# A change to a kernel

A Trainium2 kernel in raw Bass. Each change is traced through the code before it is run; then its result is given, and at the end why.

## The inputs

From the reference program:

~~~python
kernel_name = 'mk_gnn_ffn_d4_gnn_r16_c24d12'
~~~

The reference program's inputs, by name, type and shape:

~~~text
x: float32 [3125, 256]
src: int32 [53125]
dst: int32 [53125]
edge_attr_64: float32 [53125, 64]
edge_weight: float32 [53125]
L0_gnn_W: float32 [256, 256]
L0_gnn_b: float32 [256]
L0_gnn_a_src: float32 [1, 8, 32]
L0_gnn_a_trg: float32 [1, 8, 32]
L0_ffn_Wr: float32 [256, 8]
L0_ffn_br: float32 [8]
L0_ffn_W1: float32 [8, 256, 512]
L0_ffn_b1: float32 [8, 512]
L0_ffn_W2: float32 [8, 512, 256]
L0_ffn_b2: float32 [8, 256]
L0_ffn_gamma: float32 [256]
L0_ffn_beta: float32 [256]
L1_gnn_weight: float32 [256, 256]
L1_ffn_router_w1: float32 [256, 128]
L1_ffn_router_b1: float32 [128]
L1_ffn_router_w2: float32 [128, 6]
L1_ffn_router_b2: float32 [6]
L1_ffn_expert_w1: float32 [6, 256, 256]
L1_ffn_expert_b1: float32 [6, 256]
L1_ffn_expert_w2: float32 [6, 256, 256]
L1_ffn_expert_b2: float32 [6, 256]
L1_ffn_expert_w3: float32 [6, 256, 256]
L1_ffn_expert_b3: float32 [6, 256]
L2_gnn_W1: float32 [256, 256]
L2_gnn_b1: float32 [256]
L2_gnn_W2: float32 [256, 256]
L2_gnn_b2: float32 [256]
L2_gnn_W3: float32 [256, 256]
L2_gnn_b3: float32 [256]
L2_ffn_router_w: float32 [32, 256]
L2_ffn_router_b: float32 [32]
L2_ffn_W1: float32 [32, 256, 64]
L2_ffn_b1: float32 [32, 64]
L2_ffn_W2: float32 [32, 64, 256]
L2_ffn_b2: float32 [32, 256]
L3_gnn_W1: float32 [320, 256]
L3_gnn_b1: float32 [256]
L3_gnn_W2: float32 [256, 256]
L3_gnn_b2: float32 [256]
L3_gnn_Wg: float32 [320, 256]
L3_gnn_bg: float32 [256]
L3_gnn_gamma: float32 [256]
L3_gnn_beta: float32 [256]
L3_ffn_gamma: float32 [256]
L3_ffn_beta: float32 [256]
L3_ffn_Wr: float32 [256, 8]
L3_ffn_br: float32 [8]
L3_ffn_W1: float32 [8, 256, 512]
L3_ffn_b1: float32 [8, 512]
L3_ffn_W2: float32 [8, 512, 256]
L3_ffn_b2: float32 [8, 256]
~~~

## The kernel

This version passes the check below. Parts that the changes do not touch are left out, as marked.

~~~python
from contextlib import ExitStack
import concourse.bass as bass
from concourse import mybir
F32 = mybir.dt.float32
I32 = mybir.dt.int32
F32R = mybir.dt.float32r
ALU = mybir.AluOpType
ACT = mybir.ActivationFunctionType
X = mybir.AxisListType.X
RMAX = bass.bass_isa.ReduceOp.max
P = 128
NT = 25
N = P * NT
REAL = 3125
LASTP = REAL - P * (NT - 1)
EC = 128
NCH = 416
ER = 4
D = 256
KD = D // 128
RING = 5
LOT = 8
GR = 16
AL = 6
HEADS, HF = 8, 32
AROW = D + HEADS
# ... lines 27 to 42 left out
        self.sem = sem
        self.base = 0
    def at(self, n):
        return n + self.base
    def passed(self, n):
        self.base += n
# ... lines 49 to 64 left out
        self.one_hot = sig("one_hot")
        self.agg_ready = sig("agg_ready")
        self.added = sig("added")
        self.staged = sig("staged")
        self.tile_ready = sig("tile_ready")
# ... lines 70 to 74 left out
        self.relu_done = sig("relu_done")
        self.gpre_done = sig("gpre_done")
        self.gate_done = sig("gate_done")
        self.core_ready = sig("core_ready")
        self.msg_done = sig("msg_done")
# ... lines 80 to 85 left out
        self.high_kept = sig("high_kept")
        self.low_kept = sig("low_kept")
# ... lines 88 to 100 left out
        self.steps = steps
# ... lines 102 to 120 left out
def build_in(nc, io, out, ctx):
    def sb(name, shape, dt=F32, c=ctx):
        return c.enter_context(nc.sbuf_tensor(name, shape, dt))
# ... lines 124 to 140 left out
    ps = ctx.enter_context(nc.psum_tensor("ps", [128, 8, 512], F32))
# ... lines 142 to 176 left out
    t_edge = dram("t_edge", [N, 2 * D])
# ... lines 178 to 246 left out
    def normalize(tag, src, gamma=None, beta=None, to_xn=False, to_featT=False, table=None, scale=None, add_to_x=False, count=0):
        with ExitStack() as c:
# ... lines 249 to 253 left out
            with nc.Block() as block:
# ... lines 255 to 270 left out
                def _(dve):
# ... lines 272 to 316 left out
                    def add_lot(i, first):
# ... lines 318 to 324 left out
                        lot = stage[0:P, :, 0:D]
# ... lines 326 to 333 left out
                def _(act):
                    act.wait_ge(g.chain.sem, g.chain.at(PRE))
                    nc.scalar.activation(sd, var, ACT.Sqrt).then_inc(g.act_step.sem, 1)
                    def body(i, first):
                        for j in range(RING):
                            n = RING * i + j
                            if to_xn:
                                act.wait_ge(g.rows_ready.sem, g.rows_ready.at(n + 1))
                                nc.scalar.copy(xn[:, bass.ds(n, 1), :].rearrange("p a d -> p (a d)"), stage[0:P, j, 0:D]).then_inc(g.xn_copied.sem, 1)
# ... lines 343 to 376 left out
    def moments(chain, i, src):
        lot = slice(RING * i, RING * (i + 1))
# ... lines 379 to 389 left out
    def deviation(act, i, done, twice=False):
        lot = slice(RING * i, RING * (i + 1))
        grow, plus = ((1.0 + EPS) / D, eps2) if twice else (1.0 / D, eps1)
        act.wait_ge(g.var_ready.sem, g.var_ready.at(done + 1))
        nc.scalar.activation(small[:, 4, lot], small[:, 0, lot], ACT.Sqrt, bias=plus[:], scale=grow).then_inc(g.sd_ready.sem, 1)
    def scales(dve, chain, i, done, offset=True, by=None):
        lot = slice(RING * i, RING * (i + 1))
# ... lines 397 to 405 left out
    def row_of(act, t, src, lots_done):
        if t % RING == 0:
            act.wait_ge(g.scaled.sem, g.scaled.at(lots_done + 1))
        nc.scalar.activation(xn[:, t, :], src(t), ACT.Identity, bias=small[:, 6, t:t + 1], scale=small[:, 5, t:t + 1]).then_inc(g.xn_copied.sem, 1)
# ... lines 410 to 420 left out
    def turned_row(act, t, bank):
        act.wait_ge(g.turned.sem, g.turned.at(t + 1))
        nc.scalar.copy(featT[:, :, P * t:P * (t + 1)], ps[:, bank + t % 2, 0:KD * 128].rearrange("p (k t) -> p k t", k=KD)).then_inc(g.evicted.sem, 1)
    def tiles(load, turn_weights, pe_ops, dve_ops, per, sp_rows=None, feat=featT, extra=False, count=0):
# ... lines 425 to 427 left out
        with nc.Block() as block:
# ... lines 429 to 459 left out
            def _(pe):
                if NL:
                    pe.wait_ge(g.loaded.sem, g.loaded.at(16 * NL))
                for w, (d, s, rows) in enumerate(turn_weights):
                    if w >= 2:
                        pe.wait_ge(g.pe_step.sem, g.pe_step.at(w - 1))
                    nc.tensor.transpose(ps[0:128, 6 + w % 2, 0:rows], s, ident[0:rows, 0:rows]).then_inc(g.turned.sem, 1)
# ... lines 467 to 479 left out
            def _(dve):
                if NL:
                    dve.wait_ge(g.loaded.sem, g.loaded.at(16 * NL))
                for w, (d, s, rows) in enumerate(turn_weights):
                    dve.wait_ge(g.turned.sem, g.turned.at(w + 1))
                    nc.vector.tensor_copy(d, ps[0:128, 6 + w % 2, 0:rows]).then_inc(g.pe_step.sem, 1)
# ... lines 486 to 516 left out
    def begin(hst, own, shift, top, zeros, sums):
# ... lines 518 to 521 left out
        AW = AROW + HEADS
# ... lines 523 to 525 left out
        with ExitStack() as c:
# ... lines 527 to 541 left out
            rows = sb("ap_rows", [P, RING, AW], F32, c)
# ... lines 543 to 546 left out
            with nc.Block() as block:
# ... lines 548 to 573 left out
                def _(dve):
# ... lines 575 to 599 left out
                    mark(nc.vector.tensor_tensor(diff, stats[:, :, 1], stats[:, :, 4], ALU.subtract))
# ... lines 601 to 612 left out
                    link(nc.vector.tensor_tensor(part[:, 1:2], part[:, 1:2], head[:], ALU.subtract))
# ... lines 614 to 625 left out
                    def project(n):
# ... lines 627 to 631 left out
                        nc.vector.tensor_tensor(rows[:, j, :], ps[:, PB + n % 3, 0:AW], bext[:], ALU.add).then_inc(g.staged.sem, 1)
                    for n in range(NT + LAG):
                        if n < NT:
                            if n >= RING:
                                dve.wait_ge(g.turned.sem, g.turned.at(n - RING + 1))
                            nc.vector.tensor_scalar(stage[:, n % RING, 0:D], xres[:, n, :], mean[:, n:n + 1], rstd[:, n:n + 1],
                                                    ALU.subtract, ALU.mult).then_inc(g.rows_ready.sem, 1)
# ... lines 639 to 655 left out
                    nc.vector.tensor_copy(trows[:, :, HEADS:], shift[:]).then_inc(g.agg_ready.sem, 1)
                    dve.wait_ge(g.edges_in.sem, g.edges_in.at(80))
                    link(nc.vector.tensor_copy(dst_f[:], dst_i[:]))
                    mark(nc.vector.tensor_tensor(dloc[:], dst_f[:, 0, :], dst_f[:, 1, :], ALU.subtract))
# ... lines 660 to 662 left out
                def _(act):
# ... lines 664 to 672 left out
                    for k in range(KD):
                        nc.scalar.copy(by_feature(wext[:, k, 0:D]), by_head(w[:, k, :])).then_inc(g.act_step.sem, 1)
                    nc.scalar.copy(by_feature(bext[:, 0:D]), by_head(b[:])).then_inc(g.act_step.sem, 1)
                    act.wait_ge(g.chain.sem, g.chain.at(at["var"]))
                    nc.scalar.activation(sd, var, ACT.Sqrt).then_inc(g.act_step.sem, 1)
                    for n in range(NT + LAG + 1):
                        if n < NT:
                            act.wait_ge(g.turned.sem, g.turned.at(n + 1))
                            nc.scalar.copy(featT[:, :, P * n:P * (n + 1)], ps[:, n % RING, 0:KD * P].rearrange("p (k t) -> p k t", k=KD)).then_inc(g.evicted.sem, 1)
                        m = n - LAG - 1
                        if m >= 0:
                            act.wait_ge(g.staged.sem, g.staged.at(m + 1))
                            nc.scalar.copy(xn[:, m, :], rows[:, m % RING, 0:D]).then_inc(g.xn_copied.sem, 1)
                            nc.scalar.copy(hst[:, m, :], rows[:, m % RING, D:AW]).then_inc(g.xn_copied.sem, 1)
                @block.sync
                def _(sp):
# ... lines 689 to 696 left out
                    for n in range(NT):
                        j = n % RING
                        sp.wait_ge(g.staged.sem, g.staged.at(n + 1))
                        sp.dma_start(t_att[P * n:P * (n + 1), :], rows[:, j, 0:AROW]).then_inc(store[j].sem, 16)
                    sp.wait_ge(g.chain.sem, g.chain.at(at["runs"]))
                    sp.wait_ge(g.agg_ready.sem, g.agg_ready.at(1))
# ... lines 703 to 729 left out
                                pe.wait_ge(g.staged.sem, g.staged.at(m - 2))
                            for k in range(KD):
                                mm = nc.tensor.matmul(ps[:, PB + m % 3, 0:AW], featT[:, k, P * m:P * (m + 1)], wext[:, k, :], start=(k == 0), stop=(k == KD - 1))
                            mm.then_inc(g.tile_ready.sem, 1)
        g.chain.passed(count[0]), g.pe_step.passed(1), g.loaded.passed(16 * W_LOADS), g.turned.passed(NT + 1), g.targets_stored.passed(80), g.edges_in.passed(80)
        g.pool_step.passed(4), g.act_step.passed(4), g.rows_ready.passed(NT), g.evicted.passed(NT), g.tile_ready.passed(NT), g.staged.passed(NT)
# ... lines 736 to 744 stand in the diff
                                         in_offset=bass.IndirectOffsetOnAxis(ap=src_i[:, n:n + 1], axis=0)).then_inc(gath[j].sem, 16)
            if beside is not None:
                beside(n)
    def gathers_passed(ring):
        for j in range(ring):
            gath[j].passed(16 * (-(-(NCH - j) // ring)))
    def steps(eng, count, ring, parts):
        top = max(l for l, _ in parts)
        for n in range(-top, count):
            for l, f in parts:
                if 0 <= n + l < count:
                    f(n + l, (n + l) // ring, (n + l) % ring, n + l < ring)
    def att_pass(own, hst, shift, top, sums, zeros):
        LOTS = AL
        with ExitStack() as c:
            R = LOTS * ER
            rows = sb("ag_rows", [EC, R, AROW], F32, c)
            msg = sb("ag_msg", [EC, R, AROW + 1], F32, c)
            cut = Carver(featT[:].rearrange("p k n -> p (k n)"))
            hot = cut.take(128, R * EC).rearrange("p (r t) -> p r t", r=R)
# ... lines 765 to 768 left out
            high = sb("ag_high", [EC, ER, HEADS], F32, c)
            NL = NCH // ER
            EB, AB, BANKS = 0, 2, 6
            t_flat = t_dst.rearrange("p r -> (p r)")
            with nc.Block() as block:
                @block.gpsimd
                def _(pool):
                    gathers(pool, t_att, rows, R, g.msg_done)
                @block.sync
                def _(sp):
                    def body(m, i, h, first):
# ... lines 780 to 784 left out
                        for j, b in enumerate(starts(sp, nc.sync, m), ER * h):
# ... lines 786 to 795 left out
                    steps(sp, NL, LOTS, [(0, body)])
# ... lines 797 to 800 left out
                def _(dve):
                    nc.vector.memset(ps[:, AB:AB + BANKS, KD * EC:(KD + 1) * EC], 0.0).then_inc(g.added.sem, 1)
                    nc.vector.memset(msg[:, :, AROW:AROW + 1], 1.0).then_inc(g.added.sem, 1)
                    nc.vector.memset(high[:], -3e38).then_inc(g.added.sem, 1)
                    dve.wait_ge(g.added.sem, g.added.at(3))
                    def scores(m, i, h, first):
                        lot = slice(ER * h, ER * h + ER)
# ... lines 808 to 814 left out
                        nc.vector.tensor_tensor(now[:, 0], e[:, :, 0:HEADS], rows[:, lot, D:AROW], ALU.add).then_inc(g.chain.sem, 1)
# ... lines 816 to 818 left out
                        nc.vector.tensor_tensor(high[:], high[:], now[:, 1], ALU.max).then_inc(g.chain.sem, 1)
                        nc.vector.tensor_tensor(now[:, 2], now[:, 1], e[:, :, HEADS:2 * HEADS], ALU.subtract).then_inc(g.chain.sem, 1)
                    def add(m, j, b, bank):
                        n = ER * m + j
                        dve.wait_ge(g.agg_ready.sem, g.agg_ready.at(n + 1))
                        dve.wait_ge(g.added.sem, g.added.at(3 + n))
                        f = sums[:, :, bass.ds(b, EC)]
                        nc.vector.tensor_tensor(f, f, ps[:, bank, 0:(KD + 1) * EC].rearrange("p (k t) -> p k t", k=KD + 1), ALU.add).then_inc(g.added.sem, 1)
                    def bank_of(h, j):
                        return AB + (ER * h + j) % BANKS
                    def messages_and_adds(m, i, h, first):
# ... lines 830 to 832 left out
                        for j in range(ER):
# ... lines 834 to 836 left out
                            nc.vector.tensor_tensor(msg[:, s, 0:D].rearrange("p (f h) -> p f h", h=HEADS),
                                                    rows[:, s, 0:D].rearrange("p (f h) -> p f h", h=HEADS),
                                                    msg[:, s, D:AROW].unsqueeze(1).to_broadcast([EC, HF, HEADS]), ALU.mult).then_inc(g.msg_done.sem, 1)
# ... lines 840 to 844 left out
                    steps(dve, NL, LOTS, [(1, messages_and_adds), (3, scores), (0, sort_on)])
                    for j, b in enumerate(starts(dve, nc.vector, NL - 1)):
# ... lines 847 to 849 left out
                    nc.vector.tensor_reduce(flat[:, 0:1], high[:].rearrange("p c h -> p (c h)"), X, ALU.max).then_inc(g.chain.sem, 1)
# ... lines 851 to 860 left out
                def _(act):
                    def weights(m, i, h, first):
                        act.wait_ge(g.chain.sem, g.chain.at(4 * m + 4))
                        if not first:
                            act.wait_ge(g.agg_ready.sem, g.agg_ready.at(ER * (m - LOTS + 1)))
                        nc.scalar.activation(msg[:, ER * h:ER * h + ER, D:AROW], sc[:, h % 2, 2], ACT.Exp).then_inc(g.gate_done.sem, 1)
                    def by_target(m, i, h, first):
# ... lines 868 to 870 left out
                        lot = hotT[:, ER * h:ER * h + ER, :]
                        for j in range(ER):
                            last = nc.scalar.activation(lot[:, j, :], trow[:, h, j * EC:(j + 1) * EC], ACT.Square, bias=off_base[:, bass.ds(ER * m + j, 1)])
                        last.then_inc(g.evicted.sem, 1)
                        act.wait_ge(g.evicted.sem, g.evicted.at(m + 1))
                        nc.scalar.activation(lot, lot, ACT.Relu, bias=1.0, scale=-2.0).then_inc(g.turned.sem, 1)
                    def one_hots(m, i, h, first):
                        if not first:
                            act.wait_ge(g.agg_ready.sem, g.agg_ready.at(ER * (m - LOTS + 1)))
                        lot = hot[:, ER * h:ER * h + ER, :]
                        for j in range(ER):
                            last = nc.scalar.activation(lot[:, j, :], iota[:], ACT.Square, bias=dloc[:, bass.ds(ER * m + j, 1)], scale=-1.0)
                        last.then_inc(g.act_step.sem, 1)
                        act.wait_ge(g.act_step.sem, g.act_step.at(m + 1))
                        nc.scalar.activation(lot, lot, ACT.Relu, bias=1.0, scale=-2.0).then_inc(g.one_hot.sem, 1)
                    steps(act, NL, LOTS, [(5, by_target), (3, weights), (4, one_hots)])
                @block.tensor
                def _(pe):
# ... lines 889 to 896 left out
                    def products(m, i, h, first):
                        pe.wait_ge(g.one_hot.sem, g.one_hot.at(m + 1))
                        for j in range(ER):
                            n = ER * m + j
                            s = ER * h + j
                            pe.wait_ge(g.msg_done.sem, g.msg_done.at(n + 1))
                            if first and s < BANKS:
                                pe.wait_ge(g.added.sem, g.added.at(3))
                            else:
                                pe.wait_ge(g.added.sem, g.added.at(3 + n - BANKS + 1))
                            bank = AB + s % BANKS
                            for k in range(KD):
                                nc.tensor.matmul(ps[:, bank, k * EC:(k + 1) * EC], msg[:, s, k * 128:(k + 1) * 128], hot[:, s, :], start=True, stop=True)
                            nc.tensor.matmul(ps[0:EX, bank, KD * EC:KD * EC + EC], msg[:, s, D:D + EX], hot[:, s, :], start=True, stop=True).then_inc(g.agg_ready.sem, 1)
                    steps(pe, NL, LOTS, [(0, products), (4, spread)])
# ... lines 912 to 917 left out
        g.chain.passed(4 * NL + 6 + LOOP_STEPS), g.diagonal.passed(16 * (NT - EARLY_CLEARS + 1)), g.added.passed(3 + NCH), g.evicted.passed(NL)
        for s in (g.msg_done, g.agg_ready):
# ... lines 920 to 922 left out
    def edge_pass(tag, table, weight):
        with ExitStack() as c:
            rows = sb(tag + "_rows", [EC, GR, D], F32, c)
            hot = sb(tag + "_hot", [EC, GR, EC], F32, c)
            NL, LOTS = NCH // ER, GR // ER
            BANKS = 8
            with nc.Block() as block:
# ... lines 930 to 933 left out
                def _(dve):
                    nc.vector.memset(featT[:], 0.0).then_inc(g.added.sem, 1)
                    dve.wait_ge(g.added.sem, g.added.at(1))
                    def one_hots(m, i, h, first):
                        for j in range(ER):
                            nc.vector.tensor_scalar(hot[:, ER * h + j, :], iota[:], dloc[:, bass.ds(ER * m + j, 1)],
                                                    weight[:, bass.ds(ER * m + j, 1)], ALU.is_equal, ALU.mult).then_inc(g.one_hot.sem, 1)
                    def add(m, i, h, first):
                        for j, b in enumerate(starts(dve, nc.vector, m)):
                            n = ER * m + j
                            dve.wait_ge(g.agg_ready.sem, g.agg_ready.at(n + 1))
                            dve.wait_ge(g.added.sem, g.added.at(1 + n))
                            f = featT[:, :, bass.ds(b, EC)]
                            nc.vector.tensor_tensor(f, f, ps[:, (ER * h + j) % BANKS, 0:KD * EC].rearrange("p (k t) -> p k t", k=KD), ALU.add).then_inc(g.added.sem, 1)
                    steps(dve, NL, LOTS, [(LOTS - 1, one_hots), (0, add)])
                @block.tensor
                def _(pe):
                    def body(n, i, j, first):
                        pe.wait_ge(gath[j].sem, gath[j].at(16 * i + 16))
                        pe.wait_ge(g.one_hot.sem, g.one_hot.at(n + 1))
                        if not (first and j < BANKS):
                            pe.wait_ge(g.added.sem, g.added.at(1 + n - BANKS + 1))
# ... lines 956 to 958 left out
                        mm.then_inc(g.agg_ready.sem, 1)
# ... lines 960 to 976 left out
    def att_finish(sums, own, shift, top):
        with ExitStack() as c:
# ... lines 979 to 997 left out
            with nc.Block() as block:
# ... lines 999 to 1002 left out
                def _(dve):
                    nc.vector.tensor_tensor(flat(own), flat(own), flat(shift), ALU.subtract).then_inc(g.chain.sem, 1)
                @block.scalar
                def _(act):
# ... lines 1007 to 1009 left out
                    nc.scalar.activation(flat(shift), flat(shift), ACT.Exp, bias=top[0:P, 1, 0:1], scale=-1.0).then_inc(g.act_step.sem, 1)
# ... lines 1011 to 1027 left out
    def finish_sums(rw1, rb1, rw2, rb2, rh, L, E, many):
# ... lines 1029 to 1032 left out
        with ExitStack() as c:
            w = sb("fs_w", [128, KD, D], F32, c)
            with nc.Block() as block:
# ... lines 1036 to 1048 left out
                def _(pe):
                    def weigh(t):
                        if t >= ABANKS:
                            pe.wait_ge(g.added.sem, g.added.at(t - ABANKS + 1))
                        for k in range(KD):
                            mm = nc.tensor.matmul(ps[:, AB + t % ABANKS, 0:D], featT[:, k, P * t:P * (t + 1)], w[:, k, :], start=(k == 0), stop=(k == KD - 1))
                        mm.then_inc(g.agg_ready.sem, 1)
# ... lines 1056 to 1078 left out
                def _(dve):
                    chain = Chain(dve, g.chain)
                    def rows(i):
                        scales(dve, chain, i, i, offset=False)
                        for t in lot_of(i):
                            nc.vector.tensor_scalar(xn[:, t, :], xres[:, t, :], small[:, 3, t:t + 1], small[:, 5, t:t + 1], ALU.subtract, ALU.mult).then_inc(g.xn_copied.sem, 1)
                    for i in range(NLOT):
                        for t in lot_of(i):
                            dve.wait_ge(g.agg_ready.sem, g.agg_ready.at(t + 1))
                            nc.vector.tensor_tensor(xres[:, t, :], xres[:, t, :], ps[:, AB + t % ABANKS, 0:D], ALU.add).then_inc(g.added.sem, 1)
                        dve.wait_ge(g.added.sem, g.added.at(RING * (i + 1)))
# ... lines 1090 to 1097 left out
                def _(act):
                    def relu(t):
# ... lines 1100 to 1102 left out
                        nc.scalar.activation(rh[:, t % RING, :], ps[:, HB + t % 2, 0:P], ACT.Relu, bias=rb1[:]).then_inc(g.relu_done.sem, 1)
# ... lines 1104 to 1118 left out
    def convolutions():
# ... lines 1120 to 1122 left out
        HR = 4
        LOADS = NT * NQ + NT // SP_LOT
        with ExitStack() as c:
# ... lines 1126 to 1132 left out
            high = sb("cv_high", [P, HR, D], F32R, c)
            low = sb("cv_low", [P, HR, D], F32R, c)
# ... lines 1135 to 1159 left out
            with nc.Block() as block:
                @block.gpsimd
                def _(pool):
                    nc.gpsimd.iota(featT[:, 0, 0:N], [[1, N]], base=0, channel_multiplier=0, allow_small_or_imprecise_dtypes=True).then_inc(g.pool_step.sem, 1)
                    for l, q, s, n in all_halves():
                        pool.wait_ge(g.high_kept.sem, g.high_kept.at(n + 1))
                        nc.gpsimd.tensor_tensor(low[:, n % HR, :], source(l)[:, s, :], high[:, n % HR, :].bitcast(F32), ALU.subtract).then_inc(g.low_kept.sem, 1)
# ... lines 1167 to 1186 left out
                def _(pe):
                    def products(l, q, s):
# ... lines 1189 to 1191 left out
                        for k in range(KD):
                            for which, split in enumerate((high, low)):
                                if k == 0 and which == 0:
                                    pe.wait_ge(g.high_kept.sem, g.high_kept.at(v + 1))
                                elif k == 0:
                                    pe.wait_ge(g.low_kept.sem, g.low_kept.at(v + 1))
# ... lines 1198 to 1254 left out
                def _(act):
                    for l, q, s, n in all_halves():
# ... lines 1257 to 1261 left out
                        nc.scalar.copy(high[:, n % HR, :], source(l)[:, s, :]).then_inc(g.high_kept.sem, 1)
                        if q == 0 and s == NT - 1:
# ... lines 1264 to 1266 left out
                            nc.scalar.copy(shared[:, 0, :], ps[:, 4, 0:D]).then_inc(g.shared_kept.sem, 1)
                @block.vector
                def _(dve):
                    def shared_low(l):
                        dve.wait_ge(g.shared_kept.sem, g.shared_kept.at(2 * l + 1))
                        nc.vector.tensor_tensor(shared[:, 1, :], ps[:, 4, 0:D], shared[:, 0, :].bitcast(F32), ALU.subtract).then_inc(g.shared_kept.sem, 1)
# ... lines 1273 to 1283 left out
                    for l in range(LAYERS):
                        shared_low(l)
                        for q, (t0, nt) in enumerate(QUARTERS):
# ... lines 1287 to 1300 left out
        for n, sem in enumerate(wload):
# ... lines 1302 to 1306 left out
        g.high_kept.passed(NT * NQ * LAYERS), g.low_kept.passed(NT * NQ * LAYERS)
# ... lines 1308 to 1322 left out
    def collect_and_project(place, gated):
        with ExitStack() as c:
# ... lines 1325 to 1330 left out
            with nc.Block() as block:
# ... lines 1332 to 1337 left out
                def _(sp):
# ... lines 1339 to 1342 left out
                    for t in range(NT):
                        sp.wait_ge(g.hid_done.sem, g.hid_done.at(t + 1))
                        sp.dma_start(t_edge[P * t:P * (t + 1), :], h[:, t % RING, :]).then_inc(store[t % RING].sem, 16)
                        if t == RING:
                            gated_loads(sp, *gated)
# ... lines 1348 to 1365 left out
                def _(dve):
                    chain = Chain(dve, g.chain)
                    def biased(t):
# ... lines 1369 to 1372 left out
                    for i in range(NLOT):
                        dve.wait_ge(gath[i].sem, gath[i].at(16 * RING))
                        for j, t in enumerate(lot_of(i)):
# ... lines 1376 to 1380 left out
                        if i >= 2:
                            for t in lot_of(i - 2):
                                biased(t)
                        scales(dve, chain, i, i)
                    for t in range(RING * (NLOT - 2), NT):
                        biased(t)
# ... lines 1387 to 1397 left out
        g.xn_copied.passed(NT), g.turned.passed(NT), g.evicted.passed(NT), g.var_ready.passed(NLOT), g.sd_ready.passed(NLOT), g.scaled.passed(NLOT)
        for s in store:
            s.passed(16 * NLOT)
        for i in range(NLOT):
            gath[i].passed(16 * RING)
    def edge_gated(gated, gb, gcol, bcol, wr, br):
# ... lines 1404 to 1417 stand in the diff
                    def offset(n):
                        t = (n - 2 * GE) // GE
                        if n % GE or not 0 <= t < NT:
                            return
# ... lines 1422 to 1428 stand in the diff
                    sp.dma_start(gb[:, 0, :], io["L3_gnn_gamma"].partition_broadcast(P)).then_inc(g.experts_in.sem, 16)
                    sp.dma_start(wr[:], halves(io["L3_ffn_Wr"])).then_inc(g.experts_in.sem, 16)
                    sp.dma_start(br[:], io["L3_ffn_br"].partition_broadcast(P)).then_inc(g.experts_in.sem, 16)
                    with nc.allow_non_contiguous_dma(reason="512 numbers"):
                        sp.dma_start(gcol[:], io["L3_ffn_gamma"].rearrange("(k p) -> p k", p=128)).then_inc(g.experts_in.sem, 16)
                        sp.dma_start(bcol[:], io["L3_ffn_beta"].rearrange("(k p) -> p k", p=128)).then_inc(g.experts_in.sem, 16)
                    for m in range(ER, PAIRS):
                        sp.wait_ge(g.pre_ready.sem, g.pre_ready.at(2 * (m - ER) + 2))
                        attributes_in(sp, eaT, m)
                @block.tensor
                def _(pe):
                    pe.wait_ge(gated_w_in.sem, gated_w_in.at(16 * GATED_WEIGHTS))
                    def attr_products(n, i, j, first):
# ... lines 1442 to 1448 stand in the diff
                                for h in range(2):
                                    r = slice(h * DE, (h + 1) * DE)
                                    mm = nc.tensor.matmul(ps[:, 2 * pair + h, c * D:(c + 1) * D], eaT[r, pair, :], w1g[r, c * D:(c + 1) * D], start=True, stop=True)
                                    if c == 1:
                                        mm.then_inc(g.pre_ready.sem, 1)
                    def turn_pre(n, i, j, first):
                        pe.wait_ge(g.gpre_done.sem, g.gpre_done.at(n + 1))
                        for k in range(KD):
                            mm = nc.tensor.transpose(ps[:, j, k * EC:(k + 1) * EC], pre[:, j, k * 128:(k + 1) * 128], ident[:])
                        mm.then_inc(g.tile_ready.sem, 1)
                    def core(n, i, j, first):
                        pe.wait_ge(g.relu_done.sem, g.relu_done.at(n + 1))
                        for k in range(KD):
# ... lines 1462 to 1474 stand in the diff
                        act.wait_ge(g.tile_ready.sem, g.tile_ready.at(n + 1))
                        if not first:
                            act.wait_ge(g.core_ready.sem, g.core_ready.at(n - GE + 1))
                        nc.scalar.activation(rT[:, j], ps[:, j, 0:KD * EC].rearrange("p (k t) -> p k t", k=KD), ACT.Relu).then_inc(g.relu_done.sem, 1)
                    def gate(n, i, j, first):
                        act.wait_ge(g.gpre_done.sem, g.gpre_done.at(n + 1))
                        nc.scalar.activation(pre[:, j, D:2 * D], pre[:, j, D:2 * D], ACT.Sigmoid).then_inc(g.gate_done.sem, 1)
                    def one_hots(n, i, j, first):
                        if not first:
                            act.wait_ge(g.agg_ready.sem, g.agg_ready.at(n - GE + 1))
                        last = nc.scalar.activation(hot[:, j, :], iota[:], ACT.Square, bias=dloc[:, bass.ds(n, 1)], scale=-1.0)
                        if j % ER == ER - 1:
# ... lines 1487 to 1494 stand in the diff
                    dve.wait_ge(gated_w_in.sem, gated_w_in.at(16 * GATED_WEIGHTS))
                    windows = []
                    def gpre(n, i, j, first):
                        s = j
                        dve.wait_ge(g.pre_ready.sem, g.pre_ready.at(n + 1))
                        if not first:
                            dve.wait_ge(g.msg_done.sem, g.msg_done.at(2 * (n - GE + 1)))
                        dve.wait_ge(gath[j].sem, gath[j].at(16 * i + 16))
                        nc.vector.tensor_tensor(pre[:, s, :], ps[:, j, :], rows[:, j, :], ALU.add).then_inc(g.gpre_done.sem, 1)
                    def biased(n, i, j, first):
                        dve.wait_ge(g.core_ready.sem, g.core_ready.at(n + 1))
                        if not first:
                            dve.wait_ge(g.agg_ready.sem, g.agg_ready.at(n - GE + 1))
                        nc.vector.tensor_tensor(msg[:, j, :], ps[:, j, 0:D], b2[:], ALU.add).then_inc(g.msg_done.sem, 1)
                    def gated(n, i, j, first):
                        s = j
                        dve.wait_ge(g.msg_done.sem, g.msg_done.at(2 * n + 1))
                        dve.wait_ge(g.gate_done.sem, g.gate_done.at(n + 1))
                        nc.vector.tensor_tensor(msg[:, s, :], msg[:, s, :], pre[:, s, D:2 * D], ALU.mult).then_inc(g.msg_done.sem, 1)
                    def add(n, i, j, first):
                        if j % ER == 0:
                            windows[:] = starts(dve, nc.vector, (GE // ER) * i + j // ER)
                        b = windows[j % ER]
# ... lines 1518 to 1531 stand in the diff
            part = sb("fg_part", [P, RING, D], F32, c)
            ZB, LB = 5, 7
            with nc.Block() as block:
                @block.sync
                def _(sp):
                    store_rows(sp)
                @block.tensor
                def _(pe):
                    def sums_back(t):
                        if t >= RING:
                            pe.wait_ge(g.msg_done.sem, g.msg_done.at(t - RING + 1))
# ... lines 1543 to 1560 left out
                def _(dve):
                    chain = Chain(dve, g.chain)
                    for i in range(NLOT):
                        lot = lot_of(i)
# ... lines 1565 to 1568 left out
                        for j, t in enumerate(lot):
                            nc.vector.scalar_tensor_tensor(part[:, j, :], ps[:, j, 0:D], small[:, 3, t:t + 1], gb[:, 0, :], ALU.subtract, ALU.mult).then_inc(g.msg_done.sem, 1)
                        scales(dve, chain, i, 2 * i, offset=False)
                        dve.wait_ge(g.msg_done.sem, g.msg_done.at(RING * (i + 1)))
                        for j, t in enumerate(lot):
# ... lines 1574 to 1581 left out
                def _(act):
                    def turned_rows(t):
                        act.wait_ge(g.turned.sem, g.turned.at(t + 1))
                        for k in range(KD):
                            last = nc.scalar.activation(featT[:, k, P * t:P * (t + 1)], ps[:, ZB + t % 2, k * 128:(k + 1) * 128], ACT.Identity, bias=bcol[:, k:k + 1], scale=gcol[:, k:k + 1])
# ... lines 1587 to 1600 left out
        g.msg_done.passed(NT), g.tile_ready.passed(NT), g.evicted.passed(NT)
        g.xn_copied.passed(NT), g.turned.passed(NT), g.y_ready.passed(1), g.var_ready.passed(2 * NLOT), g.sd_ready.passed(2 * NLOT), g.scaled.passed(NLOT)
    def choose(L, T, E, softmaxes, picks, work, load_scale=None, index_out=None, pw=None, many=0):
# ... lines 1604 to 1609 left out
        with nc.Block() as block:
            count = [0]
            if many:
                meanwhile(block, many)
            @block.vector
            def _(dve):
# ... lines 1616 to 1622 left out
                def softmax(a):
                    link(nc.vector.tensor_reduce(v2(6), a, X, ALU.max))
                    link(nc.vector.tensor_tensor(a, a, bc(v2(6)), ALU.subtract))
# ... lines 1626 to 1643 left out
                for k in range(picks):
# ... lines 1645 to 1651 left out
                    if index_out is not None:
                        link(nc.vector.tensor_copy(index_out[0:1, k:k + 1], v2(6)[0:1, :]))
                    link(nc.vector.tensor_tensor(t3(2 + k), ie, bc(v2(6)), ALU.is_equal))
                    if k + 1 < picks:
                        link(nc.vector.tensor_scalar(t3(1), t3(2 + k), -3e38, None, ALU.mult))
                        link(nc.vector.tensor_tensor(t3(4), t3(2 + k), a, ALU.mult))
                        link(nc.vector.tensor_tensor(a, a, t3(4), ALU.subtract))
                        link(nc.vector.tensor_tensor(a, a, t3(1), ALU.add))
                if picks == 2:
                    link(nc.vector.tensor_tensor(v2(9), v2(9), v2(8), ALU.subtract))
# ... lines 1662 to 1673 left out
    def norm_route(w, bias, L, E):
# ... lines 1675 to 1677 left out
        with nc.Block() as block:
            @block.sync
            def _(sp):
                sp.dma_start(w, halves(io["L2_ffn_router_w"])).then_inc(g.loaded.sem, 16)
                sp.dma_start(bias, io["L2_ffn_router_b"].partition_broadcast(P)).then_inc(g.loaded.sem, 16)
# ... lines 1683 to 1703 left out
            def _(dve):
                chain = Chain(dve, g.chain)
                moments(chain, 0, lambda t: xres[:, t, :])
                for i in range(NLOT):
# ... lines 1708 to 1710 left out
                    for t in lot_of(i):
                        nc.vector.tensor_scalar(xn[:, t, :], xres[:, t, :], small[:, 3, t:t + 1], small[:, 5, t:t + 1], ALU.subtract, ALU.mult).then_inc(g.xn_copied.sem, 1)
# ... lines 1713 to 1729 left out
    def two_experts(w1, b1, w2, bias, acc):
        E, F = 2, 4
        with ExitStack() as c:
# ... lines 1733 to 1739 left out
            with nc.Block() as block:
# ... lines 1741 to 1769 left out
                def _(act):
                    def body(b, nt, h0, y0, first):
                        cols = nt * P
                        for e in range(E):
                            if not first:
                                act.wait_ge(g.y_ready.sem, g.y_ready.at(y0))
                            for f in range(F):
                                act.wait_ge(g.hid_ready.sem, g.hid_ready.at(h0 + e * F + f + 1))
                                nc.scalar.activation(hid[:, e, f, 0:cols], ps[:, f, 0:cols], ACT.Gelu, bias=b1[:, e, f:f + 1]).then_inc(g.hid_done.sem, 1)
                    blocks(act, body)
                @block.vector
                def _(dve):
                    def body(b, nt, h0, y0, first):
                        for t in range(nt):
                            a = tile_of(acc, BT * b + t)
                            nc.vector.tensor_tensor(a, a, bias, ALU.add).then_inc(g.staged.sem, 1)
# ... lines 1786 to 1794 left out
    def dispatch(tag, E, picks, work, take_row, put_row, expert, leads, TS, loads, many=0, place=None, wake=0):
# ... lines 1796 to 1798 left out
        with ExitStack() as c:
            by_tile = lambda k: work[:, k * NT * E:(k + 1) * NT * E].rearrange("p (t e) -> p t e", e=E)
            hot = lambda k: by_tile(2 + k)
# ... lines 1802 to 1827 left out
            with nc.Block() as block:
# ... lines 1829 to 1842 left out
                def _(act):
                    for q, lot in enumerate(lots):
                        act.wait_ge(g.tile_found.sem, g.tile_found.at(q + 1))
                        for m in lot:
                            nc.scalar.activation(by_tile_hot[:, m, :], by_tile_hot[:, m, :], ACT.Identity, scale=flat(ids)[:, m:m + 1]).then_inc(g.numbered.sem, 1)
                @block.tensor
                def _(pe):
# ... lines 1850 to 1856 left out
                    for q, lot in enumerate(lots):
                        pe.wait_ge(g.one_hot.sem, g.one_hot.at(q + 1))
# ... lines 1859 to 1861 left out
                        mm.then_inc(g.agg_ready.sem, 1)
# ... lines 1863 to 1865 left out
                def _(dve):
# ... lines 1867 to 1900 left out
                    for q, lot in enumerate(lots):
                        if q >= 2:
                            dve.wait_ge(g.agg_ready.sem, g.agg_ready.at(q - 1))
                        nc.vector.tensor_tensor(by_slot_hot[:, q % 2, 0:len(lot), :], iota[:].unsqueeze(1).to_broadcast([P, len(lot), P]),
                                                flat(pos)[:, lot.start:lot.stop].unsqueeze(2).to_broadcast([P, len(lot), P]), ALU.is_equal).then_inc(g.one_hot.sem, 1)
                        nc.vector.tensor_tensor(by_tile_hot[:, lot.start:lot.stop, :], iota[:, 0:TS].unsqueeze(1).to_broadcast([P, len(lot), TS]),
                                                flat(tile_f)[:, lot.start:lot.stop].unsqueeze(2).to_broadcast([P, len(lot), TS]), ALU.is_equal).then_inc(g.tile_found.sem, 1)
# ... lines 1908 to 1913 left out
                    dve.wait_ge(g.agg_ready.sem, g.agg_ready.at(len(lots)))
                    found, fixed, free = (back[:, q, :] for q in range(3))
# ... lines 1916 to 1929 left out
    def expert_tiles(E, TS, take_row, put_row, expert, leads, LD, hidden, last, every=0, affine=None, wake=0):
        stays = put_row is None
        NH = len(hidden)
        R = 4
# ... lines 1934 to 2162 left out
    def ffn0():
        E = 8
        CAP = float(-((-REAL * 5) // (4 * E)))
        with ExitStack() as c:
# ... lines 2167 to 2177 left out
            bias = sb("f0_bias", [P, D], F32, c)
# ... lines 2179 to 2335 left out
    def last_layers():
        with ExitStack() as c:
            gated = gated_tiles(c)
# ... lines 2339 to 2388 left out
~~~

## The check

Each version is built for the chip and then run in the instruction-level simulator with its race detector on. The run must end, and the outputs must be finite and agree with the reference within bounds. A version can fail by a data race, a semaphore race, a deadlock, NaN or inf, wrong values, a read of memory that it has not written, or a refusal by the build. The simulator fills memory that was never written with NaN and refuses most reads of bytes that still belong to an earlier tile.

## Change 1, to the kernel above

~~~diff
--- before.py
+++ after.py
@@ -736,9 +736,11 @@
         g.xn_copied.passed(2 * NT), g.agg_ready.passed(1), g.runs_in.passed(32), counted.passed(16 * EARLY_CLEARS)
         for s in store:
             s.passed(16 + 16 * NT // RING)
-    def gathers(pool, table, rows, ring, free, beside=None):
+    def gathers(pool, table, rows, ring, free, beside=None, ahead=None):
         for n in range(NCH):
             j = n % ring
+            if ahead is not None:
+                ahead(n)
             if n >= ring and n % ER == 0:
                 pool.wait_ge(free.sem, free.at(n - ring + ER))
             nc.gpsimd.indirect_dma_start(out=rows[:, j, :], out_offset=None, in_=table,
@@ -1404,14 +1406,20 @@
         DE = ATTR
         w1g, w2, b2, eaT = gated
         GE = 2 * ER
+        HG = 4
+        LOW_BEHIND = 9
         with ExitStack() as c:
             rows = sb("eg_rows", [EC, GE, 2 * D], F32, c)
-            hot = sb("eg_hot", [EC, GE, EC], F32, c)
+            hot = sb("eg_hot", [EC, GE, EC], F32R, c)
+            high = sb("eg_high", [EC, HG, D], F32R, c)
+            low = sb("eg_low", [EC, HG, D], F32R, c)
             rT = sb("eg_rT", [128, GE, KD, EC], F32, c)
             pre = sb("eg_pre", [EC, GE, 2 * D], F32, c)
             msg = sb("eg_msg", [EC, GE, D], F32, c)
             NF = 6
             PAIRS = NCH // 2
+            def sum_of(j, k, many):
+                return ps[:, (j + ER) % GE, D + k * EC:D + (k + many) * EC]
             with nc.Block() as block:
                 @block.gpsimd
                 def _(pool):
@@ -1422,7 +1430,13 @@
                         if t == 0:
                             pool.wait_ge(g.experts_in.sem, g.experts_in.at(16 * NF))
                         nc.gpsimd.tensor_tensor(xres[:, t, :], xres[:, t, :], gb[:, 1, :], ALU.add)
-                    gathers(pool, t_edge, rows, GE, g.gpre_done, beside=offset)
+                    def low_part(n):
+                        if 0 <= n < NCH:
+                            pool.wait_ge(g.high_kept.sem, g.high_kept.at(n + 1))
+                            nc.gpsimd.tensor_tensor(low[:, n % HG, :], msg[:, n % GE, :], high[:, n % HG, :].bitcast(F32), ALU.subtract).then_inc(g.low_kept.sem, 1)
+                    gathers(pool, t_edge, rows, GE, g.gpre_done, beside=offset, ahead=lambda n: low_part(n - LOW_BEHIND))
+                    for n in range(NCH - LOW_BEHIND, NCH):
+                        low_part(n)
                 @block.sync
                 def _(sp):
                     sp.dma_start(gb[:, 1, :], io["L3_gnn_beta"].partition_broadcast(P)).then_inc(g.experts_in.sem, 16)
@@ -1442,7 +1456,9 @@
                         if j % ER:
                             return
                         if not first:
-                            pe.wait_ge(g.added.sem, g.added.at(n - GE + ER + 1))
+                            pe.wait_ge(g.msg_done.sem, g.msg_done.at(2 * (n - GE + ER) - 1))
+                            if n >= GE + ER:
+                                pe.wait_ge(g.added.sem, g.added.at(n - GE + 1))
                         for pair in range(j // 2, j // 2 + ER // 2):
                             pe.wait_ge(attr_in[pair].sem, attr_in[pair].at(16 * i + 16))
                             for c in range(2):
@@ -1462,13 +1478,14 @@
                             mm = nc.tensor.matmul(ps[:, j, 0:D], rT[:, j, k, :], w2[:, k, :], start=(k == 0), stop=(k == KD - 1))
                         mm.then_inc(g.core_ready.sem, 1)
                     def agg(n, i, j, first):
-                        pe.wait_ge(g.msg_done.sem, g.msg_done.at(2 * n + 2))
+                        pe.wait_ge(g.low_kept.sem, g.low_kept.at(n + 1))
                         if j % ER == 0:
                             pe.wait_ge(g.one_hot.sem, g.one_hot.at((GE // ER) * i + j // ER + 1))
                         for k in range(KD):
-                            mm = nc.tensor.matmul(ps[:, j, k * EC:(k + 1) * EC], msg[:, j, k * 128:(k + 1) * 128], hot[:, j, :], start=True, stop=True)
+                            for which, split in enumerate((high, low)):
+                                mm = nc.tensor.matmul(sum_of(j, k, 1), split[:, n % HG, k * 128:(k + 1) * 128], hot[:, j, :], start=(which == 0), stop=(which == 1))
                         mm.then_inc(g.agg_ready.sem, 1)
-                    steps(pe, NCH, GE, [(1, core), (3, turn_pre), (0, agg), (4, attr_products)])
+                    steps(pe, NCH, GE, [(3, core), (5, turn_pre), (0, agg), (6, attr_products)])
                 @block.scalar
                 def _(act):
                     def relu(n, i, j, first):
@@ -1487,8 +1504,13 @@
                             last.then_inc(g.act_step.sem, 1)
                             lot = hot[:, j - ER + 1:j + 1, :]
                             act.wait_ge(g.act_step.sem, g.act_step.at((GE // ER) * i + j // ER + 1))
-                            nc.scalar.activation(lot, lot, ACT.Relu, bias=1.0, scale=-2.0).then_inc(g.one_hot.sem, 1)
-                    steps(act, NCH, GE, [(3, relu), (3, gate), (6, one_hots)])
+                            nc.scalar.activation(lot, lot.bitcast(F32), ACT.Relu, bias=1.0, scale=-2.0).then_inc(g.one_hot.sem, 1)
+                    def high_part(n, i, j, first):
+                        act.wait_ge(g.msg_done.sem, g.msg_done.at(2 * n + 2))
+                        if n >= HG:
+                            act.wait_ge(g.agg_ready.sem, g.agg_ready.at(n - HG + 1))
+                        nc.scalar.copy(high[:, n % HG, :], msg[:, j, :]).then_inc(g.high_kept.sem, 1)
+                    steps(act, NCH, GE, [(5, relu), (5, gate), (2, high_part), (6, one_hots)])
                 @block.vector
                 def _(dve):
                     nc.vector.memset(featT[:, :, N:N + EC], 0.0).then_inc(g.added.sem, 1)
@@ -1518,14 +1540,15 @@
                         dve.wait_ge(g.agg_ready.sem, g.agg_ready.at(n + 1))
                         dve.wait_ge(g.added.sem, g.added.at(n + 1))
                         f = featT[:, :, bass.ds(b, EC)]
-                        nc.vector.tensor_tensor(f, f, ps[:, j, 0:KD * EC].rearrange("p (k t) -> p k t", k=KD), ALU.add).then_inc(g.added.sem, 1)
-                    steps(dve, NCH, GE, [(1, biased), (4, gpre), (1, gated), (0, add)])
+                        nc.vector.tensor_tensor(f, f, sum_of(j, 0, KD).rearrange("p (k t) -> p k t", k=KD), ALU.add).then_inc(g.added.sem, 1)
+                    steps(dve, NCH, GE, [(3, biased), (6, gpre), (3, gated), (0, add)])
         gathers_passed(GE)
         for j in range(ER):
             attr_in[j].passed(16 * ((PAIRS - j + ER - 1) // ER))
         gated_w_in.passed(16 * GATED_WEIGHTS), g.experts_in.passed(16 * NF), g.added.passed(1 + NCH), g.msg_done.passed(2 * NCH)
         for s in (g.pre_ready, g.tile_ready, g.relu_done, g.gpre_done, g.gate_done, g.core_ready, g.agg_ready):
             s.passed(NCH)
+        g.high_kept.passed(NCH), g.low_kept.passed(NCH)
         g.act_step.passed(NCH // ER), g.one_hot.passed(NCH // ER)
     def finish_gated(gb, gcol, bcol, wr, br, L, E):
         with ExitStack() as c:
~~~

### Trace

1. The hunks, in order.
- `gathers` gains a hook `ahead(n)`, called before the `free` wait of gather n.
- `edge_gated`: `HG = 4`, `LOW_BEHIND = 9`; `hot` becomes F32R; new F32R tiles `high`, `low` of [128, 4, 256]; `sum_of` names bank `(j + 4) % 8`, columns 256 to 511.
- GpSimd: `low_part` waits on `high_kept`, writes `low = msg - high`, increments `low_kept`; it runs 9 behind the gathers, with a tail loop.
- PE `attr_products`: the `added` wait is replaced by a `msg_done` wait and a lower `added` wait.
- PE `agg`: waits on `low_kept`, does two matmuls per k into `sum_of`; leads become core 3, turn_pre 5, agg 0, attr 6.
- ACT: the Relu reads `lot.bitcast(F32)`; new `high_part`; leads relu 5, gate 5, high 2, one_hots 6.
- DVE: `add` reads `sum_of`; leads biased 3, gpre 6, gated 3, add 0.
- `high_kept` and `low_kept` pass NCH.

2. Order per step s. PE: core(s+3), turn_pre(s+5), agg(s), attr(s+6). ACT: relu(s+5), gate(s+5), high(s+2), one_hots(s+6). DVE: biased(s+3), gpre(s+6), gated(s+3), add(s). GpSimd trip n: low(n-9), the wait on `gpre_done` for n-4 when n is a multiple of 4, gather(n), offset(n).

3. Can the waits form a cycle? Take n a multiple of 4.
- gpre(n) at DVE step n-6 needs attr(n) at PE step n-6, which follows agg(n-6). That needs low(n-6), issued in GpSimd trip n+3. The blocking wait before it is in trip n: `gpre_done` at n-4, so gpre(n-5), DVE step n-11. Trip n+4 waits for gpre(n-1), but its low(n-5) stands before that wait.
- agg(n-4) needs low(n-4), trip n+5, hence gpre(n-1) at DVE step n-7. That follows add(n-8), which needs only agg(n-8).
- gpre(n) needs gather(n) of trip n, after low(n-9), high(n-9) at ACT step n-11 and gated(n-9) at DVE step n-12: all earlier.
- attr(n) waits `msg_done` at 2(n-4)-1 = 2(n-5)+1, biased(n-5), DVE step n-8, and `added` at n-7, add(n-8), step n-8.
- high(m) at ACT step m-2 needs gated(m), DVE step m-3, which needs gate(m) at ACT step m-5 and core(m) at PE step m-3; it needs agg(m-4), PE step m-4, which needs one_hots issued at ACT step m-7 or earlier.
- one_hots(s+6) needs agg(s-2); biased(s+3) needs agg(s-5); relu(s+5) needs turn_pre at PE step s, after agg(s-1), which needs high(s-1) at ACT step s-3.
- The last low parts, 407 to 415, come from the tail loop.
Every wait points backwards, so no cycle forms.

4. Do the counts still name the right producer? `msg_done` increments still alternate biased(n), gated(n): values 2n+1 and 2n+2. `high_kept`, `low_kept` rise once per chunk, 416 each, matching `passed(NCH)`. `added` is 1 after the memset and n+2 after add(n).

5. SBUF reuse. `high[n % 4]` is rewritten after `agg_ready` at n-3, agg(n-4), which itself waited for low(n-4), its other reader. `low[n % 4]` is written after high(n), so also after agg(n-4). `msg[j]` is rewritten by biased(n) after agg(n-8), which followed high(n-8) and low(n-8). agg(n) waits on `low_kept`, and low(n) waited on `high_kept` at n+1, so `high` and `low` are both complete. GpSimd touches SBUF only. Growth is 8 KiB per partition; the total cannot be formed from the printed lines.

6. PSUM bytes. Sum m lands in bank (m+4) % 8, columns 256 to 511, the bank of chunks m-4 and m+4. attr for chunk c writes all 512 columns of bank c % 8, and gpre(c) reads all of them.
- agg(m) against gpre(m-4): low(m) implies gated(m), far later on DVE. Closed.
- attr(n) overwrites banks of chunks n to n+3, which hold sums n-12.. and, one ring later, sums n-4 to n-1. With n = 16: banks 0 to 3 hold sums 4 to 7 (bank (4+4) % 8 = 0), then sums 12 to 15. attr(16) runs at PE step 10, after agg(10), so sums 4 to 7 are the old ones; the wait `added` at 9 means add(7) is done. This corrects step 3: the value n-7 names add(n-9). With n = 12: banks 4 to 7, sums 0 to 3, `added` at 5, add(3). With n = 8 no sum has landed in banks 0 to 3 before agg(4).
- Does agg(12), PE step 12, bank 0, overwrite the upper half before gpre(16) has read it? PE step 12 issues turn_pre(17) first, which waits for gpre(17). For agg(15), bank 3, step 15 has turn_pre(20) ahead of it. agg(m) hits the bank of chunk m+4 and turn_pre(m+5) precedes it, so gpre(m+4) is complete. At the end, agg(411) has no turn_pre(416), but turn_pre(415) at step 410 waited for gpre(415).
- attr(n) against biased(n-8) to biased(n-5) on the lower halves: the `msg_done` wait closes it.
The bytes are ordered.

7. PSUM banks. The Trainium skill, page "PSUM — Partial Sum Buffer", states that two engines on one bank and quadrant collide even at disjoint columns. Bank 0 now holds chunk 16 in columns 0 to 255 and sum 12 in columns 256 to 511, on all 128 partitions.
- relu(16), ACT step 11, reads `ps[:, 0, 0:256]` after `tile_ready` at 17, turn_pre(16) at PE step 11. agg(12) writes bank 0 at PE step 12. Its waits: core(15) needs relu(15) only; turn_pre(17) needs gpre(17), DVE step 11; `low_kept` at 13 needs high(12), ACT step 10, before relu(16); `one_hot` for lot 3 comes from ACT step 9. gpre(17) needs gated(9), attr(16) and gather(17), none after relu(16). Nothing orders the ACT read against the PE write.
- The first instance: agg(4) writes bank 0 at PE step 4; relu(8) reads bank 0 at ACT step 3; high(4) is at ACT step 2. Unordered in the same way.
- core(16), PE step 13, writes bank 0 after relu(16); add(12), DVE step 12, reads bank 0 after agg(12). core(16) does not wait on `added`, so this pair is unordered too, as is add(12) against relu(16).

8. Written-bits. agg(m) issues start and stop for each k back to back, and matmuls run in program order, so no other `start=True` falls inside a group.

9. Operand types. Both matmul operands are F32R; `high` and `low` are written as in `convolutions`. The Square writes an F32R `hot` and the Relu reads it as F32; the Trainium skill does not say whether the builder restricts this. One-hot values 0 and 1 are exact.

10. Weighing. No deadlock, no count mismatch and no overlap of bytes is found, and high plus low keeps the value. What remains is the shared bank: agg(m) against relu(m+4), first agg(4) against relu(8) in bank 0, and core(m+4) against add(m), lack an ordering wait on every trip. The accesses touch disjoint columns, so the failure depends on the detector working by bank; the check lists a bank conflict as a data race. The forecast is a data race at bank 0.

Verdict before the run: it fails with a data race (chance of passing: 30 in 100).

### Result

The version failed with a data race.

~~~text
PsumBankConflict: PSUM bank conflict (core 0): PE WRITE(ps) and the earlier Activation READ(ps) both use PSUM bank 4, partitions 0-31, and nothing orders them: the earlier instruction is Activation instruction #2237 and engine PE is only synchronized with Activation instructions through #2235.
Prior Instruction I-50416 : ACT Activation wait:S[tile_ready]>=295 out=[dt.float32@eg_rT_set+1024:[[2048, 128], [1, 256]]] in=[dt.float32@ps_set+2048:[[4096, 128], [1, 256]], 0, 1, 0] func=ActivationFunctionType.Relu  update:S[relu_done]++1
Current Instruction I-44517 :  PE Matmult wait:S[one_hot]>=529 out=[dt.float32@ps_set+2304:[[4096, 128], [1, 128]]] in=[dt.float32r@eg_hot_set:[[1024, 128], [1, 128]], dt.float32r@eg_high_set:[[1024, 128], [1, 128]]] start_tensor_calc=True stop_tensor_calc=False tile_size=(128, 128) tile_position=(0, 0) 
~~~

## Trying a fix

Step 7 found this fault. The Relu reads bank 4 into `eg_rT` slot 4 and the write at `ps_set+2304` is its upper half, using slot 0 of `eg_hot`: relu(4) against agg(0), a pair earlier than the step's first instance. The step's core(m+4) against add(m) needs closing too.

~~~diff
--- before.py
+++ after.py
@@ -1475,4 +1475,6 @@
                     def core(n, i, j, first):
                         pe.wait_ge(g.relu_done.sem, g.relu_done.at(n + 1))
+                        if n >= ER:
+                            pe.wait_ge(g.added.sem, g.added.at(n - ER + 2))
                         for k in range(KD):
                             mm = nc.tensor.matmul(ps[:, j, 0:D], rT[:, j, k, :], w2[:, k, :], start=(k == 0), stop=(k == KD - 1))
@@ -1480,4 +1482,5 @@
                     def agg(n, i, j, first):
                         pe.wait_ge(g.low_kept.sem, g.low_kept.at(n + 1))
+                        pe.wait_ge(g.relu_done.sem, g.relu_done.at(min(n + ER + 1, NCH)))
                         if j % ER == 0:
                             pe.wait_ge(g.one_hot.sem, g.one_hot.at((GE // ER) * i + j // ER + 1))
~~~

agg(n) now follows relu(n+4), ACT step n-1, and core(n) follows add(n-4), DVE step n-4, one step before core's own PE step n-3. Both waits point backwards, so no cycle forms; `min` caps the last four counts at 416. add(n) follows relu(n+4) through agg(n). The remaining risk is a later fault hidden by this one, such as the F32R view of `hot` or memory in left-out lines. Chance of passing: 85 in 100.

The patched version passed the check.

The pass confirms the cause and both waits together; neither was tested alone. It cures the fault, giving up overlap of agg(n) with relu(n+4) and of core(n) with add(n-4). The patched version was not run on a chip. The cause's "a pair earlier" should be four pairs, and the write covers columns 256 to 383, half the "upper half". That the trip is the first is likely only: the count bases are left out.

## Why change 1 failed

The deciding rule is in the Trainium skill, "PSUM — Partial Sum Buffer": two engines on one bank and quadrant collide even at disjoint columns. On a chip an overlap would raise `PSUM_COLLISION` and could give wrong reads (not run).

In the original kernel `agg` wrote bank j after `msg_done` at 2n+2, which follows relu(n) through core, biased and gated.

The trace in hindsight. Step 7 decided it. It is false in "The first instance: agg(4) writes bank 0", repeated in step 10 as "first agg(4) against relu(8) in bank 0": by the code it is agg(0), PE step 0, bank (0+4) % 8 = 4, against relu(4), ACT step -1. The forecast "a data race at bank 0" names the wrong bank for the same reason. Step 10's "on every trip" is too wide: the last four sums, 412 to 415, have no chunk m+4. Step 3's "add(n-8)" for `added` at n-7 is add(n-9), as step 6 corrected.

Step 10's "the check lists a bank conflict as a data race" is unsupported: the check names a data race and does not mention bank conflicts; only the result shows that one is counted so. The result settles that the detector works by bank. It also settles that the build accepted the extra 8 KiB, which step 5 could not total from printed lines, and the F32R `hot` left open in step 9. The pass of the patched version bears out the absence of a cycle found in step 3, now with two more waits.

To carry over. When a change moves a matmul output into free columns of a PSUM bank that another pipeline stage still uses, check the new write and its reader against every other access to that bank in the same 32-partition quadrants, starting from trip 0: any two of them on different engines must be ordered.
